# Causal attention, routed table layers and a gated delta-rule layer in sequence

A Trainium2 kernel in raw Bass, and a series of changes to it. Each change is traced through the code, then its result is given.

The kernel keeps 16 sequences of 256 tokens in `stream` and runs four stages over them: attention, a routed table layer, a gated delta-rule layer and the routed layer again, each closed by a count of `stage_done`. The delta-rule stage loops over 4 head groups and, inside each, over the 16 sequences, with `n = g * SEQS + b`. The sync queue loads `w4` and `w_o` per group and `xTb` and `abc` per sequence; the tensor queue projects into the eight PSUM banks, the Activation and vector queues form the convolutions, and `LT` and its 32-by-32 diagonal blocks in `BDL` feed an iterative block inverse and a solve. Inside these loops the hand-overs between queues are semaphore waits on counts that grow with `n` or `g`, and the vector queue orders its own dependent steps with `Chain.link` or with a wait on a count that it raised itself.

## The inputs

The reference program's inputs, by name, type and shape:

~~~text
L0_attn_a_x: float32 [16, 256, 256]
L0_attn_a_w_qkv: float32 [768, 256]
L0_attn_a_b_qkv: float32 [768]
L0_attn_a_w_out: float32 [256, 256]
L0_attn_a_b_out: float32 [256]
L0_attn_b_Wq: float32 [256, 2048]
L0_attn_b_Wk: float32 [256, 2048]
L0_attn_b_Wv: float32 [256, 2048]
L0_attn_b_Wa: float32 [256, 16]
L0_attn_b_ba: float32 [16]
L0_attn_b_Wb: float32 [256, 16]
L0_attn_b_bb: float32 [16]
L0_attn_b_Wg: float32 [256, 2048]
L0_attn_b_Wo: float32 [2048, 256]
L0_attn_b_conv_q_w: float32 [2048, 1, 4]
L0_attn_b_conv_q_b: float32 [2048]
L0_attn_b_conv_k_w: float32 [2048, 1, 4]
L0_attn_b_conv_k_b: float32 [2048]
L0_attn_b_conv_v_w: float32 [2048, 1, 4]
L0_attn_b_conv_v_b: float32 [2048]
L0_attn_b_ln_w: float32 [128]
L0_attn_b_ln_b: float32 [128]
L0_ffn_ln_gamma: float32 [256]
L0_ffn_ln_beta: float32 [256]
L0_ffn_spline_bases: float32 [64, 4, 16]
L0_ffn_spline_slopes: float32 [64, 4, 16]
L0_ffn_output_scale: float32 [64]
~~~

## The kernel

This version passes the check below. Parts that the changes do not touch are left out, as marked.

~~~python
from contextlib import ExitStack
import numpy as np
import concourse.bass as bass
from concourse import mybir
F32 = mybir.dt.float32
BF16 = mybir.dt.bfloat16
ALU = mybir.AluOpType
ACT = mybir.ActivationFunctionType
AX = mybir.AxisListType
P = 128
SEQS, SEQ, C = 16, 256, 256
TPS = SEQ // P
TILES = SEQS * TPS
CT = C // P
HEADS, HD = 16, 16
HALF = HD // 2
SLOT = 32
UNITS = 12
EPS = 1e-5
MASKED = -1e30
ROUTES, SLICE, CLUSTER, GRID = 64, 4, 8, 16
TABW = 2 * SLICE * GRID + 3
FG = 4
FSTEPS = TILES // FG
FAR = 1e30
DH, DK = 16, 128
HG = 4
GROUPS = DH // HG
TAPS = 4
BLK = 32
PROBS = HG * TPS
KAPPA2 = 1.0 / DK
KAPPA = float(DK) ** -0.5
class Chain:
    def __init__(self, eng, sem, base=0):
        self.eng, self.sem, self.base, self.n = eng, sem, base, 0
    def link(self, ins):
        self.n += 1
        ins.then_inc(self.sem, 1)
        self.eng.wait_ge(self.sem, self.base + self.n)
def program(nc, io, stop=99):
    ctx = ExitStack()
    with ctx:
        def sb(name, shape, dt=F32):
            return ctx.enter_context(nc.sbuf_tensor(name, shape, dt))
        def sem(name):
            return ctx.enter_context(nc.semaphore(name))
        bank = [ctx.enter_context(nc.psum_tensor(f"bank{i}", [P, 512], F32)) for i in range(8)]
# ... lines 49 to 57 left out
        xT_dram = nc.dram_tensor("xT_scratch", [SEQS, P, CT * SEQ], F32).ap()
        decay_dram = nc.dram_tensor("decay_scratch", [SEQS, DH, SEQ], F32).ap()
# ... lines 60 to 68 left out
        def sa(name, shape, dt=F32):
            return stack_a.enter_context(nc.sbuf_tensor(name, shape, dt))
# ... lines 71 to 95 left out
        def sf(name, shape, dt=F32):
            return stack_f.enter_context(nc.sbuf_tensor(name, shape, dt))
# ... lines 98 to 142 left out
        def sc(name, shape, dt=F32):
            return stack_c.enter_context(nc.sbuf_tensor(name, shape, dt))
# ... lines 145 to 178 left out
        LT = sc("LT", [P, TPS, HG, P])
        MT = sc("MT", [P, TPS, HG, P])
        BDL = sc("BDL", [P, TPS, HG, P])
        BDT = sc("BDT", [P, TPS, HG, P])
        BDN = sc("BDN", [P, TPS, HG, P])
        Cc = sc("Cc", [P, TPS, HG, BLK])
        Rc = sc("Rc", [P, TPS, HG, BLK])
        GT = sc("GT", [P, TPS, HG, P])
        y = sc("y", [P, HG, DK])
        r1 = sc("r1", [P, HG, DK])
        U = sc("U", [P, TPS, HG, DK])
        Uw = sc("Uw", [P, HG, DK])
        wgt = sc("wgt", [P, HG])
        S = sc("S", [P, HG, DK])
# ... lines 193 to 201 left out
        A = {k: sem("A_" + k) for k in (
            "xn", "xTp", "xT", "qkv", "rope", "v", "rotp", "qkT", "score", "shift", "exp", "pT",
            "probT", "av", "att", "attTp", "attT", "yout", "res", "var", "rstd")}
        R = {k: sem("R_" + k) for k in (
            "loaded", "var", "rs", "z", "added", "xf", "sign", "minT", "table", "pass1",
            "fix", "ohTp", "ohT", "selp", "sel", "pick0", "xs", "delta", "scat", "res", "cons")}
        Z = {k: sem("Z_" + k) for k in (
# ... lines 209 to 216 left out
        def _(sp):
            for g in range(4):
                n = TILES // 4
                sp.dma_start(stream[:, g * n:(g + 1) * n, :],
                             io["x"][g * n * P:(g + 1) * n * P, :].rearrange("(n p) c -> p n c", p=P)
                             ).then_inc(loaded_x, 16)
            sp.dma_start(w_qkv[:], io["w_qkv"].rearrange("(k p) n -> p k n", p=P)).then_inc(loaded_a, 16)
            sp.dma_start(w_out[:], io["w_out"].rearrange("(k p) n -> p k n", p=P)).then_inc(loaded_a, 16)
            sp.dma_start(b_qkv[:], io["b_qkv"].rearrange("(a n) -> a n", a=1)).then_inc(loaded_a, 16)
            sp.dma_start(b_out[:], io["b_out"].rearrange("(a n) -> a n", a=1)).then_inc(loaded_a, 16)
            sp.dma_start(cosT[:], io["cos"].rearrange("(j p) n -> p j n", p=P)).then_inc(loaded_a, 16)
            sp.dma_start(sinT[:], io["sin"].rearrange("(j p) n -> p j n", p=P)).then_inc(loaded_a, 16)
            def routed_loads():
                row = io["slopes"].rearrange("(a r) j k -> a (r j) k", a=1)
                sp.dma_start(gam[:], io["gamma"].rearrange("(a n) -> a n", a=1).broadcast_to([P, C])).then_inc(R["loaded"], 16)
                sp.dma_start(bet[:], io["beta"].rearrange("(a n) -> a n", a=1).broadcast_to([P, C])).then_inc(R["loaded"], 16)
                sp.dma_start(sl_all[:], row.broadcast_to([P, C, GRID])).then_inc(R["loaded"], 16)
                w = SLICE * GRID
                sp.dma_start(table[:, 0:w], io["bases"].rearrange("r j k -> r (j k)")).then_inc(R["loaded"], 16)
                sp.dma_start(table[:, w:2 * w], io["slopes"].rearrange("r j k -> r (j k)")).then_inc(R["loaded"], 16)
                sp.dma_start(table[:, 2 * w:2 * w + 1], io["oscale"].rearrange("(r a) -> r a", a=1)).then_inc(R["loaded"], 16)
            sp.wait_ge(stage_done, 1)
            if stop > 1:
                routed_loads()
                sp.wait_ge(stage_done, 2)
            if stop > 2:
                sp.dma_start(w_ab[:, :, 0:DH], io["Wa"].rearrange("(k p) n -> p k n", p=P)).then_inc(Z["wab"], 16)
                sp.dma_start(w_ab[:, :, DH:], io["Wb"].rearrange("(k p) n -> p k n", p=P)).then_inc(Z["wab"], 16)
                sp.dma_start(b_ab[:, 0:DH], io["ba"].rearrange("(a n) -> a n", a=1)).then_inc(Z["wab"], 16)
                sp.dma_start(b_ab[:, DH:], io["bb"].rearrange("(a n) -> a n", a=1)).then_inc(Z["wab"], 16)
                sp.dma_start(b_a[:], io["ba"].rearrange("(n a) -> n a", a=1)).then_inc(Z["wab"], 16)
                sp.dma_start(ln_w[:], io["ln_w"].rearrange("(n a) -> n a", a=1)).then_inc(Z["wab"], 16)
                sp.dma_start(ln_b[:], io["ln_b"].rearrange("(n a) -> n a", a=1)).then_inc(Z["wab"], 16)
                for n, k in enumerate("qkv"):
                    sp.dma_start(conv_w[:, n], io[f"cw_{k}"]).then_inc(Z["wab"], 16)
                    sp.dma_start(conv_b[:, n], io[f"cb_{k}"]).then_inc(Z["wab"], 16)
                with sp.Fori(0, SEQS) as b:
                    sp.wait_ge(Z["xT"], 2 * b + 2)
                    sp.dma_start(xT_dram[b], cxT[:].rearrange("p k t -> p (k t)")).then_inc(Z["stored"], 16)
                    sp.wait_ge(Z["rows"], b + 1)
                    sp.dma_start(decay_dram[b], alpha_z[:]).then_inc(Z["stored"], 16)
                sp.wait_ge(Z["stored"], 32 * SEQS)
                with sp.Fori(0, GROUPS) as g:
                    sp.wait_ge(Z["yout"], SEQS * g)
                    sp.wait_ge(Z["conv"], SEQS * 12 * g)
                    for k, w in enumerate(("Wq", "Wk", "Wv", "Wg")):
                        sp.dma_start(w4[:, k], io[w].rearrange("(k p) n -> p k n", p=P)[:, :, bass.ds(g * HG * DK, HG * DK)]).then_inc(Z["wg"], 16)
                    sp.dma_start(w_o[:], io["Wo"].rearrange("(h p) n -> p h n", p=P)[:, bass.ds(g * HG, HG), :]).then_inc(Z["wg"], 16)
                    with sp.Fori(0, SEQS) as b:
                        n = g * SEQS + b
                        sp.wait_ge(Z["proj"], 8 * n)
                        sp.dma_start(xTb[:].rearrange("p k t -> p (k t)"), xT_dram[b]).then_inc(Z["xin"], 16)
                        sp.wait_ge(Z["dec"], n)
                        row = decay_dram.rearrange("b (g h) t -> b g (h t)", g=GROUPS)[bass.ds(b, 1), bass.ds(g, 1), :]
                        sp.dma_start(abc[:].rearrange("p h t -> p (h t)"),
                                     row.rearrange("a b n -> (a b) n").broadcast_to([P, HG * SEQ])).then_inc(Z["abc"], 16)
                sp.wait_ge(stage_done, 3)
            if stop > 3:
                routed_loads()
                sp.wait_ge(stage_done, 4)
            for g in range(4):
                n = TILES // 4
                sp.dma_start(io["out"][g * n * P:(g + 1) * n * P, :].rearrange("(n p) c -> p n c", p=P),
                             stream[:, g * n:(g + 1) * n, :]).then_inc(stored, 16)
            sp.wait_ge(stored, 64)
        @block.gpsimd
        def _(pool):
            ch = Chain(pool, p_step)
            ch.link(pool.memset(ident[:], 0.0))
            ch.link(pool.affine_select(out=ident[:], in_=ident[:], compare_op=ALU.not_equal, fill=1.0,
                                       base=0, pattern=[[-1, P]], channel_multiplier=1))
            pool.tensor_copy(identb[:], ident[:]).then_inc(consts, 1)
            pool.memset(ones_row[:], 1.0).then_inc(consts, 1)
            pool.memset(half_neg[:], -0.5).then_inc(consts, 1)
# ... lines 291 to 303 left out
            def routed(turn):
# ... lines 305 to 308 left out
                c1.link(pool.iota(kgridi[:], [[1, GRID + 1]], base=0, channel_multiplier=0))
                pool.tensor_copy(rank[:], ranki[:]).then_inc(R["cons"], 1)
                pool.tensor_copy(kgrid[:], kgridi[:]).then_inc(R["cons"], 1)
                pool.memset(run_min[:], 2 * FAR).then_inc(R["cons"], 1)
                pool.memset(run_nmax[:], 2 * FAR).then_inc(R["cons"], 1)
                with pool.Fori(0, FSTEPS) as s:
                    n = s + FSTEPS * turn
# ... lines 316 to 332 left out
            def pstep_base(turn):
                return n0 + 2 * turn
            if stop > 1:
                routed(0)
            if stop > 2:
                pool.wait_ge(stage_done, 2)
                base = n0 + 4
                cc = Chain(pool, p_step, base)
                for i in range(PROBS):
                    pool.tensor_copy(id_many[:, i], ident[:]).then_inc(Z["cons"], 1)
                for q in range(P // BLK):
                    qs = slice(q * BLK, (q + 1) * BLK)
                    pool.wait_ge(Z["cons"], PROBS + q)
                    pool.tensor_scalar(id2c[qs, :], ident[qs, q * BLK:(q + 1) * BLK], 2.0, 0.0, ALU.mult, ALU.add).then_inc(Z["cons"], 1)
                pool.wait_ge(Z["cons"], PROBS + P // BLK)
                for m in (BDL, BDT, BDN):
                    pool.memset(m[:], 0.0).then_inc(Z["cons"], 1)
                pool.tensor_copy(LT[:].rearrange("p c h t -> p (c h) t")[:, :, 0:1], id_many[:, :, 0:1]).then_inc(Z["cons"], 1)
                pool.wait_ge(Z["var"], 1)
                pool.tensor_tensor(rstd[:], rstd[:], half_neg[:], ALU.pow).then_inc(Z["rstd"], 1)
                with pool.Fori(0, GROUPS * SEQS) as n:
                    pool.wait_ge(Z["X"], 8 * n)
                    pool.wait_ge(Z["LM"], 2 * n + 2)
                    for q in range(P // BLK):
                        qs = slice(q * BLK, (q + 1) * BLK)
                        pool.wait_ge(Z["bdl"], 4 * n + q)
                        pool.tensor_copy(BDL[qs, :, :, q * BLK:(q + 1) * BLK].rearrange("p c h t -> p (c h) t"),
                                         LT[qs, :, :, q * BLK:(q + 1) * BLK].rearrange("p c h t -> p (c h) t")).then_inc(Z["bdl"], 1)
                    pool.wait_ge(Z["bdl"], 4 * n + 4)
                    pool.wait_ge(Z["ovar"], n + 1)
                    pool.tensor_tensor(ors[:], ovar[:], half_neg[:, 0:PROBS], ALU.pow).then_inc(Z["ors"], 1)
                    for c in range(TPS):
                        pool.wait_ge(Z["oT"], 2 * n + c + 1)
                        pool.wait_ge(Z["gate"], 2 * n + 2)
                        pool.wait_ge(Z["yout"], n)
                        pool.tensor_tensor(oG[:, c], oT[:, c], gT[:, :, c * P:(c + 1) * P], ALU.mult).then_inc(Z["oG"], 1)
            if stop > 3:
                routed(1)
        @block.scalar
        def _(act):
            act.wait_ge(consts, 11)
            with act.Fori(0, SEQS) as b:
                act.wait_ge(A["xTp"], b + 1)
                act.copy(xT[:].rearrange("p k t -> p (k t)"), bank[0][:]).then_inc(A["xT"], 1)
                for j in range(TPS):
                    act.wait_ge(A["qkv"], 2 * b + 2)
                    act.copy(vx[:, j, :, 0:HD], bank[3][:, j * C:(j + 1) * C].rearrange("p (h d) -> p h d", d=HD)).then_inc(A["v"], 1)
                for m in range(4):
                    act.wait_ge(A["rotp"], 4 * b + m + 1)
                    dst = (qT, kT)[m % 2]
                    act.copy(dst[:, :, (m // 2) * P:(m // 2 + 1) * P], bank[4 + m][:].rearrange("p (g t) -> p g t", g=4)).then_inc(A["qkT"], 1)
                for u in range(UNITS + 1):
                    if u < UNITS:
                        act.wait_ge(A["shift"], UNITS * b + u + 1)
                        act.activation(prob[:, u % 2], prob[:, u % 2], ACT.Exp, scale=float(HD) ** -0.5).then_inc(A["exp"], 1)
                    if u >= 1:
                        act.wait_ge(A["pT"], UNITS * b + u)
                        if u >= 3:
                            act.wait_ge(A["av"], UNITS * b + u - 2)
                        act.copy(probT[:, (u - 1) % 2], bank[6 + (u - 1) % 2][:]).then_inc(A["probT"], 1)
                act.wait_ge(A["attTp"], b + 1)
                act.copy(attT[:].rearrange("p k t -> p (k t)"), bank[0][:]).then_inc(A["attT"], 1)
            def routed(turn):
                with act.Fori(0, FSTEPS) as s:
# ... lines 397 to 399 left out
                with act.Fori(0, FSTEPS) as s:
                    n = s + FSTEPS * turn
                    act.wait_ge(R["ohTp"], n + 1)
                    act.copy(ohT[:].rearrange("r f t -> r (f t)"), bank[0][0:ROUTES, :]).then_inc(R["ohT"], 1)
                    act.wait_ge(R["selp"], n + 1)
                    act.wait_ge(R["delta"], n)
                    for h in range(2):
                        act.copy(selr[:, 2 * h:2 * h + 2, :], bank[1 + h][:].rearrange("p (i w) -> p i w", i=2)[:, :, 0:TABW]).then_inc(R["sel"], 1)
            if stop > 1:
                routed(0)
            if stop > 2:
                act.wait_ge(Z["wab"], 16 * 13)
                with act.Fori(0, SEQS) as b:
                    act.wait_ge(Z["xTp"], b + 1)
                    act.wait_ge(Z["stored"], 32 * b)
                    for k in range(CT):
                        act.copy(cxT[:, k], bank[0][:, k * SEQ:(k + 1) * SEQ]).then_inc(Z["xT"], 1)
                    act.wait_ge(Z["abp"], 2 * b + 1)
                    act.activation(beta[:, bass.ds(2 * b, 2), :], bank[1][:, 0:2 * 2 * DH].rearrange("p (j n) -> p j n", j=2)[:, :, DH:], ACT.Sigmoid).then_inc(Z["ab"], 1)
# ... lines 419 to 424 left out
                with act.Fori(0, GROUPS) as g:
                    with act.Fori(0, SEQS) as b:
                        n = g * SEQS + b
                        for kind in range(3):
                            act.wait_ge(Z["proj"], 8 * n + 2 * kind + 2)
                            act.wait_ge(Z["silu"], 3 * n)
                            for i in range(HG):
                                act.activation(acc[:, kind, i], bank[2 * kind + i // 2][:, (i % 2) * SEQ:(i % 2 + 1) * SEQ], ACT.Identity,
                                               scale=conv_w[:, kind, bass.ds(g * HG + i, 1), TAPS - 1:TAPS].rearrange("p a b -> p (a b)"),
                                               bias=conv_b[:, kind, bass.ds(g * HG + i, 1)]).then_inc(Z["tap"], 1)
                        act.wait_ge(Z["oG"], 2 * n)
                        for i in range(2):
                            act.wait_ge(Z["proj"], 8 * n + 7 + i)
                            act.activation(gT[:, 2 * i:2 * i + 2, :].rearrange("p h t -> p (h t)"), bank[6 + i][:], ACT.Sigmoid).then_inc(Z["gate"], 1)
                        for kind in range(3):
                            act.wait_ge(Z["conv"], 12 * n + 4 * kind + 4)
                            if kind < 2:
                                dst = kq[:, :, :, 1 - kind, :]
                                src = acc[:, kind].rearrange("p h (c t) -> p h c t", c=TPS)
                            else:
                                dst, src = vT[:], acc[:, kind]
                            act.activation(dst, src, ACT.Silu).then_inc(Z["silu"], 1)
                        for c in range(TPS):
                            act.wait_ge(Z["vTp"], 3 * n + c + 1)
                            act.copy(vn[:, c].rearrange("p h v -> p (h v)"), bank[4 + c][:]).then_inc(Z["vn"], 1)
                        act.wait_ge(Z["vTp"], 3 * n + 3)
                        act.copy(kn[:].rearrange("p h v -> p (h v)"), bank[6][:]).then_inc(Z["vn"], 1)
                        for lev in range(4):
                            for c in range(TPS):
                                act.wait_ge(Z["Y"], 8 * n + 2 * lev + c + 1)
                                act.copy(Cc[:, c].rearrange("p h t -> p (h t)"), bank[6 + c][:, 128:256]).then_inc(Z["Cev"], 1)
                        act.wait_ge(Z["Up"], 2 * n + 1)
                        act.copy(U[:, 0].rearrange("p h v -> p (h v)"), bank[2][:]).then_inc(Z["Uev"], 1)
                        act.wait_ge(Z["Op"], 2 * n + 1)
                        act.copy(o[:, 0].rearrange("p h v -> p (h v)"), bank[5][:]).then_inc(Z["oev"], 1)
                        act.wait_ge(Z["Sp"], n + 1)
                        act.copy(S[:].rearrange("p h v -> p (h v)"), bank[3][:]).then_inc(Z["Sev"], 1)
                        act.wait_ge(Z["QS"], n + 1)
                        for i in range(HG):
                            act.activation(oi[:, i], bank[6][:, i * DK:(i + 1) * DK], ACT.Copy,
                                           scale=gam_q[:, bass.ds(2 * b + 1, 1), bass.ds(g * HG + i, 1)].rearrange("p a b -> p (a b)")).then_inc(Z["oi"], 1)
                        act.wait_ge(Z["Up"], 2 * n + 2)
                        act.copy(U[:, 1].rearrange("p h v -> p (h v)"), bank[2][:]).then_inc(Z["Uev"], 1)
                        for c in range(TPS):
                            act.wait_ge(Z["oTp"], 2 * n + c + 1)
# ... lines 470 to 474 left out
        def _(dve):
# ... lines 476 to 495 left out
            PER_A = 7
# ... lines 497 to 542 left out
            def routed(turn, base):
                dve.wait_ge(R["loaded"], 96 * (turn + 1))
                dve.wait_ge(R["cons"], 4 * (turn + 1))
                c = Chain(dve, v_step, base)
                c.link(dve.tensor_reduce(sl_sum[:], sl_all[:], AX.X, ALU.add))
# ... lines 548 to 551 left out
                PER = 26
# ... lines 553 to 669 left out
            if stop > 2:
# ... lines 671 to 673 left out
                PER_P = 4
# ... lines 675 to 694 left out
                c = Chain(dve, v_step, base)
                dve.tensor_scalar(beta_k[:], beta[:], KAPPA2, None, ALU.mult)
                c.link(dve.tensor_scalar(beta_q[:], beta[:], KAPPA, None, ALU.mult))
                base = base + c.n
                dve.wait_ge(Z["cons"], PROBS + 4 + 4)
                PER_C = 12 * 3 + 2 + 40
                with dve.Fori(0, GROUPS) as g:
                    with dve.Fori(0, SEQS) as b:
                        n = g * SEQS + b
                        c = Chain(dve, v_step, base + PER_C * n)
                        for kind in range(3):
                            for i in range(HG):
                                dve.wait_ge(Z["tap"], 12 * n + 4 * kind + 2 * (i // 2) + 2)
                                pj = bank[2 * kind + i // 2][:, (i % 2) * SEQ:(i % 2 + 1) * SEQ]
                                for tap in range(1, TAPS):
                                    wcol = conv_w[:, kind, bass.ds(g * HG + i, 1), TAPS - 1 - tap:TAPS - tap].rearrange("p a b -> p (a b)")
                                    ins = dve.scalar_tensor_tensor(out=acc[:, kind, i, tap:], in0=pj[:, 0:SEQ - tap], scalar=wcol,
                                                                   in1=acc[:, kind, i, tap:], op0=ALU.mult, op1=ALU.add)
                                    if tap < TAPS - 1:
                                        c.link(ins)
                                    else:
                                        ins.then_inc(Z["conv"], 1)
                        dve.wait_ge(Z["abc"], 16 * n + 16)
                        dve.tensor_tensor_scan(dec[:].rearrange("p h t -> p (h t)"), abc[:].rearrange("p h t -> p (h t)"),
                                               id_many[:].rearrange("p n t -> p (n t)"), 0.0, ALU.mult, ALU.add).then_inc(Z["dec"], 1)
                        dve.wait_ge(Z["dec"], n + 1)
                        for tc in range(TPS):
                            dve.wait_ge(Z["kq"], 2 * n + tc + 1)
                            dve.wait_ge(Z["Gp"], 2 * n)
                            for i in range(HG):
                                src = bank[2 * tc + i // 2][:, (i % 2) * 2 * P:(i % 2 + 1) * 2 * P]
                                bk = beta_k[:, bass.ds(2 * b + tc, 1), bass.ds(g * HG + i, 1)].rearrange("p a b -> p (a b)")
                                bq = beta_q[:, bass.ds(2 * b + tc, 1), bass.ds(g * HG + i, 1)].rearrange("p a b -> p (a b)")
                                dve.scalar_tensor_tensor(out=LT[:, tc, i, 1:P], in0=src[:, 1:P], scalar=bk,
                                                         in1=dec[:, i, tc * P:tc * P + P - 1], op0=ALU.mult, op1=ALU.mult)
                                ins = dve.scalar_tensor_tensor(out=MT[:, tc, i, :], in0=src[:, P:2 * P], scalar=bq,
                                                               in1=dec[:, i, tc * P:(tc + 1) * P], op0=ALU.mult, op1=ALU.mult)
                            c.link(ins)
                            dve.tensor_tensor(LT[:, tc, :, 1:P], LT[:, tc, :, 1:P], id_many[:, 0:HG, 1:P], ALU.add).then_inc(Z["LM"], 1)
                        dve.wait_ge(Z["LM"], 2 * n + 2)
                        dve.wait_ge(Z["Up"], 2 * n)
                        for q in range(P // BLK):
                            qs = slice(q * BLK, (q + 1) * BLK)
                            qc = slice(q * BLK, (q + 1) * BLK)
                            c_ = LT[qs, :, :, qc].rearrange("p c h t -> p (c h) t")
                            ins = dve.tensor_tensor(BDT[qs, :, :, qc].rearrange("p c h t -> p (c h) t"),
                                                    id2c[qs, :].unsqueeze(1).broadcast_to([BLK, PROBS, BLK]), c_, ALU.subtract)
                            c.link(ins)
                        for q in range(P // BLK):
                            qs = slice(q * BLK, (q + 1) * BLK)
                            c.link(dve.transpose(Cc[qs].rearrange("p c h t -> p (c h) t"), BDT[qs, :, :, qs].rearrange("p c h t -> p (c h) t")))
                        dve.memset(pad[:], 0.0).then_inc(Z["t1"], 1)
                        for lev in range(4):
                            for tc in range(TPS):
                                dve.wait_ge(Z["X"], 8 * n + 2 * lev + tc + 1)
                                dve.tensor_tensor(Rc[:, tc], id2c[:].unsqueeze(1).broadcast_to([P, HG, BLK]),
                                                  bank[6 + tc][:, 0:HG * BLK].rearrange("p (h t) -> p h t", t=BLK), ALU.subtract).then_inc(Z["Rr"], 1)
                            for tc in range(TPS):
                                dve.wait_ge(Z["Cev"], 8 * n + 2 * lev + tc + 1)
                                for q in range(P // BLK):
                                    qs = slice(q * BLK, (q + 1) * BLK)
                                    ins = dve.transpose(BDT[qs, tc, :, qs], Cc[qs, tc])
                                ins.then_inc(Z["Tn"], 1)
                        for q in range(P // BLK):
                            qs = slice(q * BLK, (q + 1) * BLK)
                            ins = dve.tensor_copy(BDN[qs, :, :, qs].rearrange("p c h t -> p (c h) t"), Cc[qs].rearrange("p c h t -> p (c h) t"))
                        ins.then_inc(Z["bdn"], 1)
                        for tc in range(TPS):
                            dve.wait_ge(Z["Gp"], 2 * n + tc + 1)
                            dve.tensor_tensor(GT[:, tc], id_many[:, 0:HG], bank[tc][:].rearrange("p (h t) -> p h t", h=HG), ALU.subtract).then_inc(Z["Gev"], 1)
                        for tc in range(TPS):
                            if tc == 0:
# ... lines 767 to 780 left out
                            if tc == 0:
                                c.link(dve.tensor_tensor(wgt[:], dec[:, :, P - 1], beta[:, bass.ds(2 * b, 1), bass.ds(g * HG, HG)].rearrange("p a b -> p (a b)"), ALU.mult))
                                dve.wait_ge(Z["Uev"], 2 * n + 1)
                                dve.tensor_tensor(Uw[:], U[:, 0], wgt[:].unsqueeze(2).broadcast_to([P, HG, DK]), ALU.mult).then_inc(Z["Uev"], 0) if False else \
                                    c.link(dve.tensor_tensor(Uw[:], U[:, 0], wgt[:].unsqueeze(2).broadcast_to([P, HG, DK]), ALU.mult))
                                dve.memset(pad[:], 0.0).then_inc(Z["on"], 1)
# ... lines 787 to 808 left out
                base = base + PER_C * GROUPS * SEQS
                dve.wait_ge(Z["res"], GROUPS * SEQS)
                dve.memset(pad[:], 0.0).then_inc(stage_done, 1)
            if stop > 3:
                base = routed(1, base)
        @block.tensor
        def _(pe):
# ... lines 816 to 842 left out
                def heads_of(u):
                    r, part = u // 3, u % 3
                    return [(g, r) for g in (range(4) if part == 0 else (2 * (part - 1), 2 * (part - 1) + 1))], (0 if part == 0 else 1)
                def scores(u):
                    hs, j = heads_of(u)
                    bk = bank[4 + u % 2]
                    if u >= 2:
                        pe.wait_ge(A["shift"], UNITS * b + u - 1)
                    pe.matmul(bk[:], identb[:], (maskd if j == 0 else masko)[:].rearrange("p a s -> p (a s)"), start=True, stop=True)
                    w = (j + 1) * P
                    for m, (g, r) in enumerate(hs):
                        pr = slice(SLOT * r, SLOT * r + HD)
                        mm = pe.matmul(bk[:, m * w:(m + 1) * w], qT[pr, g, j * P:(j + 1) * P], kT[pr, g, 0:w], start=False,
                                       stop=True, skip_group_check=True)
                    mm.then_inc(A["score"], 1)
                def weigh(u):
                    pe.wait_ge(A["exp"], UNITS * b + u + 1)
                    if u >= 2:
                        pe.wait_ge(A["probT"], UNITS * b + u - 1)
                    for m in range(4):
                        mm = pe.transpose(bank[6 + u % 2][:, m * P:(m + 1) * P], prob[:, u % 2, m * P:(m + 1) * P], ident[:])
                    mm.then_inc(A["pT"], 1)
                def apply(u):
                    hs, j = heads_of(u)
                    pe.wait_ge(A["probT"], UNITS * b + u + 1)
                    if u == 0:
                        pe.wait_ge(A["v"], 2 * b + 2)
                    for m, (g, r) in enumerate(hs):
                        h = 4 * g + r
                        for st in range(j + 1):
                            mm = pe.matmul(bank[(3, 1)[j]][:, h * (HD + 1):(h + 1) * (HD + 1)],
                                           probT[:, u % 2, (m * (j + 1) + st) * P:(m * (j + 1) + st + 1) * P], vx[:, st, h, :],
                                           start=(st == 0), stop=(st == j))
                    mm.then_inc(A["av"], 1)
# ... lines 877 to 895 left out
            def routed(turn):
                pe.wait_ge(R["pass1"], turn + 1)
                for m, src in enumerate((run_min, run_nmax)):
                    for i in range(FG):
                        mm = pe.transpose(bank[3 + m][0:ROUTES, i * P:(i + 1) * P], src[:, i, :], ident[:])
                    mm.then_inc(R["minT"], 1)
                pe.wait_ge(R["table"], turn + 1)
                with pe.Fori(0, FSTEPS) as s:
                    n = s + FSTEPS * turn
                    pe.wait_ge(R["fix"], n + 1)
                    pe.transpose(bank[0][:, 0:P], ident[:], ident[:])
                    for i in range(FG):
                        mm = pe.transpose(bank[0][0:ROUTES, i * P:(i + 1) * P], oh_fix[:, i, :], ident[:])
                    mm.then_inc(R["ohTp"], 1)
                    pe.wait_ge(R["ohT"], n + 1)
# ... lines 911 to 916 left out
            if stop > 2:
                pe.wait_ge(Z["wab"], 16 * 13)
                with pe.Fori(0, SEQS) as b:
                    pe.wait_ge(Z["xn"], 2 * b + 2)
                    for k in range(CT):
                        for j in range(TPS):
                            mm = pe.transpose(bank[0][:, k * SEQ + j * P:k * SEQ + (j + 1) * P], cxn[:, j, k * P:(k + 1) * P], ident[:])
                    mm.then_inc(Z["xTp"], 1)
                    pe.wait_ge(Z["xT"], 2 * b + 2)
                    for j in range(TPS):
                        dst = bank[1][:, j * 2 * DH:(j + 1) * 2 * DH]
                        pe.matmul(dst, ones_row[:], b_ab[:], start=True, stop=False)
                        for k in range(CT):
                            mm = pe.matmul(dst, cxT[:, k, j * P:(j + 1) * P], w_ab[:, k, :], start=False, stop=(k == CT - 1))
                    mm.then_inc(Z["abp"], 1)
                    for k in range(CT):
                        mm = pe.matmul(bank[2][0:DH, 0:SEQ], w_ab[:, k, 0:DH], cxT[:, k, :], start=(k == 0), stop=(k == CT - 1))
                    mm.then_inc(Z["abp"], 1)
                    pe.wait_ge(Z["rows"], b + 1)
                    pe.wait_ge(Z["gam"], 2 * b)
                    for m, src in enumerate((gam_row, gprev_row)):
                        for j in range(TPS):
                            mm = pe.transpose(bank[3][:, (2 * m + j) * DH:(2 * m + j + 1) * DH], src[:, j * P:(j + 1) * P], ident[0:DH, 0:DH])
                    mm.then_inc(Z["gamp"], 1)
                pe.wait_ge(Z["ab"], 2 * SEQS)
                pe.wait_ge(Z["gam"], 2 * SEQS)
                with pe.Fori(0, GROUPS) as g:
                    pe.wait_ge(Z["wg"], 80 * g + 80)
                    with pe.Fori(0, SEQS) as b:
                        n = g * SEQS + b
                        pe.wait_ge(Z["xin"], 16 * n + 16)
                        pe.wait_ge(Z["res"], n)
                        for m in range(8):
                            for i in range(2):
                                h = 2 * (m % 2) + i
                                for k in range(CT):
                                    mm = pe.matmul(bank[m][:, i * SEQ:(i + 1) * SEQ], w4[:, m // 2, k, h * DK:(h + 1) * DK], xTb[:, k, :],
                                                   start=(k == 0), stop=(k == CT - 1))
                            mm.then_inc(Z["proj"], 1)
                        pe.wait_ge(Z["silu"], 3 * n + 2)
                        pe.wait_ge(Z["conv"], 12 * n + 8)
                        for c in range(TPS):
                            for i in range(HG):
# ... lines 960 to 963 left out
                        for c in range(TPS):
                            for i in range(HG):
                                mm = pe.transpose(bank[4 + c][:, i * DK:(i + 1) * DK], vT[:, i, c * P:(c + 1) * P], ident[:])
                            mm.then_inc(Z["vTp"], 1)
                        pe.wait_ge(Z["gate"], 2 * n + 2)
                        for i in range(HG):
                            mm = pe.transpose(bank[6][:, i * DK:(i + 1) * DK], kq[:, i, 0, 0, :], ident[:])
                        mm.then_inc(Z["vTp"], 1)
                        pe.wait_ge(Z["vn"], 3 * n + 3)
                        pe.wait_ge(Z["bdl"], 4 * n + 4)
                        pe.wait_ge(Z["t1"], n + 1)
                        for lev in range(4):
                            for c in range(TPS):
                                if lev:
                                    pe.wait_ge(Z["Cev"], 8 * n + 2 * lev - 1 + c)
                                for i in range(HG):
                                    mm = pe.matmul(bank[6 + c][:, i * BLK:(i + 1) * BLK], BDL[:, c, i], Cc[:, c, i], start=True, stop=True)
                                mm.then_inc(Z["X"], 1)
                            for c in range(TPS):
# ... lines 983 to 993 left out
                        def solve(c, rhs):
                            for sw in range(3):
                                src = rhs if sw == 0 else y
                                if sw:
                                    pe.wait_ge(Z["yv"], 6 * n + 3 * c + sw)
                                for i in range(HG):
                                    mm = pe.matmul(bank[7][:, i * DK:(i + 1) * DK], GT[:, c, i], src[:, i], start=True, stop=True)
                                mm.then_inc(Z["ap"], 1)
                            pe.wait_ge(Z["yv"], 6 * n + 3 * c + 3)
                            for i in range(HG):
                                mm = pe.matmul(bank[2][:, i * DK:(i + 1) * DK], BDT[:, c, i], y[:, i], start=True, stop=True)
                            mm.then_inc(Z["Up"], 1)
# ... lines 1006 to 1041 left out
def kernel(**inputs):
# ... lines 1043 to 1062 left out
    io = {k: nc.dram_tensor(f"in_{k}", v.shape, mybir.dt.from_np(v.dtype), kind="ExternalInput").ap() for k, v in arrays.items()}
    io["out"] = nc.dram_tensor("out", [SEQS * SEQ, C], F32, kind="ExternalOutput").ap()
# ... lines 1065 to 1068 left out
~~~

## The check

Each version is built for the chip and then run in the instruction-level simulator with its race detector on. The run must end, and the outputs must be finite and agree with the reference within bounds. A version can fail by a data race (a PSUM bank conflict among them), a semaphore race, a deadlock, NaN or inf, wrong values, a read of memory that it has not written, or a refusal by the build. The simulator fills memory that was never written with NaN and refuses most reads of bytes that still belong to an earlier tile.

## Change 1, to the kernel above

~~~diff
--- before.py
+++ after.py
@@ -258,7 +258,6 @@
                 sp.wait_ge(Z["stored"], 32 * SEQS)
                 with sp.Fori(0, GROUPS) as g:
                     sp.wait_ge(Z["yout"], SEQS * g)
-                    sp.wait_ge(Z["conv"], SEQS * 12 * g)
                     for k, w in enumerate(("Wq", "Wk", "Wv", "Wg")):
                         sp.dma_start(w4[:, k], io[w].rearrange("(k p) n -> p k n", p=P)[:, :, bass.ds(g * HG * DK, HG * DK)]).then_inc(Z["wg"], 16)
                     sp.dma_start(w_o[:], io["Wo"].rearrange("(h p) n -> p h n", p=P)[:, bass.ds(g * HG, HG), :]).then_inc(Z["wg"], 16)
@@ -351,14 +350,6 @@
                 pool.wait_ge(Z["var"], 1)
                 pool.tensor_tensor(rstd[:], rstd[:], half_neg[:], ALU.pow).then_inc(Z["rstd"], 1)
                 with pool.Fori(0, GROUPS * SEQS) as n:
-                    pool.wait_ge(Z["X"], 8 * n)
-                    pool.wait_ge(Z["LM"], 2 * n + 2)
-                    for q in range(P // BLK):
-                        qs = slice(q * BLK, (q + 1) * BLK)
-                        pool.wait_ge(Z["bdl"], 4 * n + q)
-                        pool.tensor_copy(BDL[qs, :, :, q * BLK:(q + 1) * BLK].rearrange("p c h t -> p (c h) t"),
-                                         LT[qs, :, :, q * BLK:(q + 1) * BLK].rearrange("p c h t -> p (c h) t")).then_inc(Z["bdl"], 1)
-                    pool.wait_ge(Z["bdl"], 4 * n + 4)
                     pool.wait_ge(Z["ovar"], n + 1)
                     pool.tensor_tensor(ors[:], ovar[:], half_neg[:, 0:PROBS], ALU.pow).then_inc(Z["ors"], 1)
                     for c in range(TPS):
@@ -449,6 +440,12 @@
                             act.copy(vn[:, c].rearrange("p h v -> p (h v)"), bank[4 + c][:]).then_inc(Z["vn"], 1)
                         act.wait_ge(Z["vTp"], 3 * n + 3)
                         act.copy(kn[:].rearrange("p h v -> p (h v)"), bank[6][:]).then_inc(Z["vn"], 1)
+                        act.wait_ge(Z["X"], 8 * n)
+                        act.wait_ge(Z["LM"], 2 * n + 2)
+                        for q in range(P // BLK):
+                            qs = slice(q * BLK, (q + 1) * BLK)
+                            act.copy(BDL[qs, :, :, qs].rearrange("p c h t -> p (c h) t"),
+                                     LT[qs, :, :, qs].rearrange("p c h t -> p (c h) t")).then_inc(Z["bdl"], 1)
                         for lev in range(4):
                             for c in range(TPS):
                                 act.wait_ge(Z["Y"], 8 * n + 2 * lev + c + 1)
@@ -934,6 +931,7 @@
                     mm.then_inc(Z["abp"], 1)
                     pe.wait_ge(Z["rows"], b + 1)
                     pe.wait_ge(Z["gam"], 2 * b)
+                    pe.transpose(bank[3][:, 0:P], ident[:], ident[:])
                     for m, src in enumerate((gam_row, gprev_row)):
                         for j in range(TPS):
                             mm = pe.transpose(bank[3][:, (2 * m + j) * DH:(2 * m + j + 1) * DH], src[:, j * P:(j + 1) * P], ident[0:DH, 0:DH])
~~~

The change drops the `Z["conv"]` wait before the weight loads, moves the `BDL` block copies from the Pool queue to the Activation queue, and adds a transpose of `ident` into `bank[3]`. Two things are to be checked: whether `Z["yout"]` alone orders every earlier read of `w4` and `w_o` before their reload, and whether the moved copies keep `BDL` and `LT` ordered without a cycle of waits.

`Z["conv"]` at `SEQS * 12 * g` proved the taps of kinds 0 to 2, and so `Z["proj"]` up to 8n + 6 for the last sequence, n = 16g - 1. Its gate steps m = 6 and 7, which read `w4[:, 3]`, and the reads of `w_o` already rested on `Z["yout"]` alone, which counts a sequence once its `oG`, formed behind `Z["gate"]` at 2n + 2 and so behind `Z["proj"]` at 8n + 8, has been consumed. Matmuls complete in program order (the Trainium skill, "TensorE: Matmul & The Clock Gate"), so once m = 7 has finished, m = 0 to 5 have too.

The moved copies follow `act.wait_ge(Z["X"], 8 * n)`, which ends the matmuls on the old `BDL`, and `Z["LM"]` at 2n + 2, which the vector queue raises after writing `LT` and after 16 counts of `Z["cons"]`, the Pool memsets among them. It rewrites `LT` only after its waits on `Z["X"]` of sequence n, whose matmuls follow `pe.wait_ge(Z["bdl"], 4 * n + 4)`. Ahead of that wait the tensor queue needs `Z["silu"]`, `Z["gate"]` and `Z["vn"]`, all issued by Activation before the copies, and the vector queue raises `Z["LM"]` ahead of its waits on `Z["X"]` and `Z["Cev"]` of sequence n, so no circle closes.

The added transpose follows `pe.wait_ge(Z["gam"], 2 * b)`, as do the four that overwrite columns 0 to 63.

Verdict: it passes the check.

Result: the version passed the check.

## Change 2, on top of change 1

~~~diff
--- before.py
+++ after.py
@@ -258,9 +258,10 @@
                 sp.wait_ge(Z["stored"], 32 * SEQS)
                 with sp.Fori(0, GROUPS) as g:
                     sp.wait_ge(Z["yout"], SEQS * g)
+                    sp.wait_ge(Z["conv"], SEQS * 12 * g)
                     for k, w in enumerate(("Wq", "Wk", "Wv", "Wg")):
-                        sp.dma_start(w4[:, k], io[w].rearrange("(k p) n -> p k n", p=P)[:, :, bass.ds(g * HG * DK, HG * DK)]).then_inc(Z["wg"], 16)
-                    sp.dma_start(w_o[:], io["Wo"].rearrange("(h p) n -> p h n", p=P)[:, bass.ds(g * HG, HG), :]).then_inc(Z["wg"], 16)
+                        sp.dma_start(w4[:, k], io[w].rearrange("(k p) (g n) -> g p k n", p=P, g=GROUPS)[g]).then_inc(Z["wg"], 16)
+                    sp.dma_start(w_o[:], io["Wo"].rearrange("(g h p) n -> g p h n", p=P, g=GROUPS)[g]).then_inc(Z["wg"], 16)
                     with sp.Fori(0, SEQS) as b:
                         n = g * SEQS + b
                         sp.wait_ge(Z["proj"], 8 * n)
@@ -939,9 +940,9 @@
                 pe.wait_ge(Z["ab"], 2 * SEQS)
                 pe.wait_ge(Z["gam"], 2 * SEQS)
                 with pe.Fori(0, GROUPS) as g:
-                    pe.wait_ge(Z["wg"], 80 * g + 80)
                     with pe.Fori(0, SEQS) as b:
                         n = g * SEQS + b
+                        pe.wait_ge(Z["wg"], 80 * g + 80)
                         pe.wait_ge(Z["xin"], 16 * n + 16)
                         pe.wait_ge(Z["res"], n)
                         for m in range(8):
~~~

The change restores the `Z["conv"]` wait, selects each group's weights by a split axis indexed with `g` instead of `bass.ds`, and moves the tensor queue's `Z["wg"]` wait into the sequence loop. Two things are to be checked: whether the new views give `w4` and `w_o` the same elements for each `g`, and whether the moved wait precedes every read of them.

`HG * DK` is 512 and `GROUPS` is 4, so 16 heads of 128 give 2048 columns. The old source took row k * 128 + p and column g * 512 + n. Splitting the columns as `(g n)` leaves n at 512, so `[g]` names the same row and column. For `w_o` both forms name row (4g + h) * 128 + p with h from 0 to 3. The axis orders `p k n` and `p h n` are unchanged, and `xT_dram[b]` already indexes a DRAM view by a loop value.

The moved wait is the first instruction of the sequence loop, and no instruction stands between the two loop headers, so every tensor instruction of the group follows its first pass. Five loads of 16 make 80, so `80 * g + 80` means all five have landed. The next group's loads wait for `Z["conv"]` at 192 (g + 1). That count needs `Z["proj"]` of sequence 16g + 15, raised by matmuls behind the group's sixteenth wait, and it asks nothing of the group to be loaded.

Verdict: it passes the check.

Result: the version passed the check.

## Change 3, to the kernel above

~~~diff
--- before.py
+++ after.py
@@ -941,9 +941,9 @@
                 pe.wait_ge(Z["ab"], 2 * SEQS)
                 pe.wait_ge(Z["gam"], 2 * SEQS)
                 with pe.Fori(0, GROUPS) as g:
-                    pe.wait_ge(Z["wg"], 80 * g + 80)
                     with pe.Fori(0, SEQS) as b:
                         n = g * SEQS + b
+                        pe.wait_ge(Z["wg"], 80 * g + 80)
                         pe.wait_ge(Z["xin"], 16 * n + 16)
                         pe.wait_ge(Z["res"], n)
                         for m in range(8):
~~~

The change moves the tensor queue's wait on `Z["wg"]` from the group loop into the sequence loop, so that it runs once per sequence with the same threshold. Two things are to be checked: whether every matmul that reads `w4` or `w_o` still comes behind that wait, and whether `Z["wg"]` stays at `80 * g + 80` until the group's last such wait has passed.

After the move no instruction stands between `with pe.Fori(0, GROUPS) as g:` and the inner loop header, and the wait is the first instruction of the inner body. The projection matmuls on `w4` come behind it in the same pass, and any tensor read of `w_o` in the group comes behind the first of the 16 passes. Four loads into `w4` and one into `w_o` raise `Z["wg"]` by 16 each, 80 per group, so `80 * g + 80` is reached only when all five have landed. Passes 2 to 16 find it met.

The next counts come from the loads of group g + 1, behind `sp.wait_ge(Z["conv"], SEQS * 12 * g)`, which is then 192 (g + 1). Twelve counts arise per sequence, so sequence 16g + 15 must have been convolved. Its convolutions wait for `Z["tap"]`, its taps for `Z["proj"]`, and the projection matmuls stand behind the group's sixteenth wait. That wait has therefore passed. Within the group loop, the loads of group g themselves wait on counts of sequences below 16g, so nothing circular arises.

Verdict: it passes the check.

Result: the version passed the check.

## Change 4, to the kernel above

~~~diff
--- before.py
+++ after.py
@@ -347,7 +347,7 @@
                 pool.wait_ge(Z["cons"], PROBS + P // BLK)
                 for m in (BDL, BDT, BDN):
                     pool.memset(m[:], 0.0).then_inc(Z["cons"], 1)
-                pool.tensor_copy(LT[:].rearrange("p c h t -> p (c h) t")[:, :, 0:1], id_many[:, :, 0:1]).then_inc(Z["cons"], 1)
+                pool.memset(LT[:, :, :, 0:1], 0.0).then_inc(Z["cons"], 1)
                 pool.wait_ge(Z["var"], 1)
                 pool.tensor_tensor(rstd[:], rstd[:], half_neg[:], ALU.pow).then_inc(Z["rstd"], 1)
                 with pool.Fori(0, GROUPS * SEQS) as n:
@@ -704,7 +704,7 @@
                         c = Chain(dve, v_step, base + PER_C * n)
                         for kind in range(3):
                             for i in range(HG):
-                                dve.wait_ge(Z["tap"], 12 * n + 4 * kind + 2 * (i // 2) + 2)
+                                dve.wait_ge(Z["tap"], 12 * n + 4 * kind + i + 1)
                                 pj = bank[2 * kind + i // 2][:, (i % 2) * SEQ:(i % 2 + 1) * SEQ]
                                 for tap in range(1, TAPS):
                                     wcol = conv_w[:, kind, bass.ds(g * HG + i, 1), TAPS - 1 - tap:TAPS - tap].rearrange("p a b -> p (a b)")
@@ -730,6 +730,9 @@
                                 ins = dve.scalar_tensor_tensor(out=MT[:, tc, i, :], in0=src[:, P:2 * P], scalar=bq,
                                                                in1=dec[:, i, tc * P:(tc + 1) * P], op0=ALU.mult, op1=ALU.mult)
                             c.link(ins)
+                            l1 = LT[:, tc].rearrange("p h t -> p (h t)")
+                            if tc == 0:
+                                pass
                             dve.tensor_tensor(LT[:, tc, :, 1:P], LT[:, tc, :, 1:P], id_many[:, 0:HG, 1:P], ALU.add).then_inc(Z["LM"], 1)
                         dve.wait_ge(Z["LM"], 2 * n + 2)
                         dve.wait_ge(Z["Up"], 2 * n)
~~~

The change fills column 0 of `LT` by a zero memset instead of a copy from `id_many`, waits on `Z["tap"]` per head instead of per pair, and adds an unused view `l1`. Two things are to be checked: whether the vector queue's reads of a `bank` stay apart from the Activation queue's accesses to it, and whether column 0 of `LT` holds what the block inverse needs.

`bank[0]` holds heads 0 and 1 of kind 0, 256 columns each on all 128 partitions. The Activation queue issues its four `ACT.Identity` passes with no wait between them, each raising `Z["tap"]` by one. The old threshold gave 2, 2, 4, 4 over the heads; `i + 1` gives 1, 2, 3, 4. At n = 0 and kind 0 the vector queue passes at one count and reads columns 0 to 254 of `bank[0]` for head 0. The Activation pass for head 1 reads columns 256 to 511 of that bank, and nothing orders the two. The Trainium skill, "PSUM — Partial Sum Buffer", counts this as a collision, reads against reads and disjoint columns included. Head 2 has the same gap on `bank[1]`.

The printed vector instructions that write `LT` cover columns `1:P`. Column 0 of `id_many` carried the unit diagonal in partition 0; the memset leaves zero there, so `id2c` minus the block starts at 2 instead of 1 and the inverse is wrong. That second fault shows only after `LT` is used, behind the convolution reads, so the data race on `bank[0]` is met first.

Verdict: it fails with a data race.

Result: the version failed with a data race.

~~~text
PsumBankConflict: PSUM bank conflict (core 0): DVE READ(bank0) and the earlier Activation READ(bank0) both use PSUM bank 0, partitions 0-31, and nothing orders them: the earlier instruction is Activation instruction #642 and engine DVE is only synchronized with Activation instructions through #641. Two engines may not access one 2048-byte PSUM bank within the same 32-partition quadrant at the same time, reads included and whether or not their bytes overlap (here partitions 0-127 on Activation and 0-127 on DVE): the bank is one single-ported RAM per partition and the hardware does not arbitrate. On trn2 the NEFF runs to completion and NRT reports TRAINIUM_NC_ERROR_TYPE_PSUM_COLLISION (NRT_EXEC_COMPLETED_WITH_ERR, code 1004), a colliding read can return corrupted data and a colliding Activation or DVE write is mostly dropped; measured for every pairing of a PE write, an Activation read or write and a DVE read or write in one block, clean across quadrants and across banks. Order the two with a semaphore wait, or put them on different banks. (neuron-cc's scheduler fences such pairs, in a pass concourse does not run; Tile serializes the accesses to each PSUM bank.)
[cut]
~~~

## Change 5, on top of change 1

~~~diff
--- before.py
+++ after.py
@@ -258,6 +258,7 @@
                 sp.wait_ge(Z["stored"], 32 * SEQS)
                 with sp.Fori(0, GROUPS) as g:
                     sp.wait_ge(Z["yout"], SEQS * g)
+                    sp.wait_ge(Z["conv"], SEQS * 12 * g)
                     for k, w in enumerate(("Wq", "Wk", "Wv", "Wg")):
                         sp.dma_start(w4[:, k], io[w].rearrange("(k p) n -> p k n", p=P)[:, :, bass.ds(g * HG * DK, HG * DK)]).then_inc(Z["wg"], 16)
                     sp.dma_start(w_o[:], io["Wo"].rearrange("(h p) n -> p h n", p=P)[:, bass.ds(g * HG, HG), :]).then_inc(Z["wg"], 16)
@@ -939,9 +940,9 @@
                 pe.wait_ge(Z["ab"], 2 * SEQS)
                 pe.wait_ge(Z["gam"], 2 * SEQS)
                 with pe.Fori(0, GROUPS) as g:
-                    pe.wait_ge(Z["wg"], 80 * g + 80)
                     with pe.Fori(0, SEQS) as b:
                         n = g * SEQS + b
+                        pe.wait_ge(Z["wg"], 80 * g + 80)
                         pe.wait_ge(Z["xin"], 16 * n + 16)
                         pe.wait_ge(Z["res"], n)
                         for m in range(8):
~~~

The change restores the sync queue's wait on `Z["conv"]` before each group's weight loads and moves the tensor queue's wait on `Z["wg"]` into the sequence loop. Two things are to be checked: whether the `Z["conv"]` count of `SEQS * 12 * g` is reachable before group `g` is loaded, and whether `Z["wg"]` holds at `80 * g + 80` across all of that group's waits.

The vector queue raises `Z["conv"]` on the last tap of each head and kind, 4 times 3, so 12 per sequence and 192 per group. For group g the threshold is 192g, which sequences 0 to 16g - 1 supply. Those sequences need weights of earlier groups and the `xTb` and `abc` loads, and the sync queue has issued all of these before it returns to the outer loop. At g = 0 the threshold is zero. The wait is reachable and holds back nothing that it depends on.

The moved wait is the first instruction of the sequence loop, ahead of the projection matmuls on `w4`, with no tensor instruction between the two loop headers. Five loads of 16 bring `Z["wg"]` to `80 * g + 80`. The next group's loads stand behind `Z["conv"]` at 192 (g + 1), which takes the convolutions of sequence 16g + 15. These follow its taps, the taps follow its `Z["proj"]`, and those matmuls stand behind the sixteenth wait. The count therefore stays at `80 * g + 80` through all 16 passes.

Verdict: it passes the check.

Result: the version passed the check.
